# Experts stage: waits and issue order of the sync engine's weight and bias loads

A Trainium2 kernel in raw Bass, reviewed for correctness before it was run.

## The reference

~~~python
import numpy as np
import jax
import jax.numpy as jnp
def _softmax(x, axis=-1):
    return jax.nn.softmax(x, axis=axis)
def _gelu(x):
    return jax.nn.gelu(x, approximate=True)
def _silu(x):
    return jax.nn.silu(x)
def _sigmoid(x):
    return jax.nn.sigmoid(x)
def _layernorm(x, axis=-1, eps=1e-05):
    m = jnp.mean(x, axis=axis, keepdims=True)
    v = jnp.var(x, axis=axis, keepdims=True)
    return (x - m) / jnp.sqrt(v + eps)
def _scatter_add(tgt, idx, src, axis=0):
    return tgt.at[idx].add(src)
def _segment_sum(src, seg, n):
    return jax.ops.segment_sum(src, seg, n)
kernel_name = 'mk_hybrid_d1_jaxref_r4_9f74d3'
def setup_inputs(seed: int=0):
    np.random.seed(seed)
    _w = jnp.asarray
    def _L0_attn_a_setup():
        import jax, jax.numpy as jnp
        import numpy as np
        B, T, D = (2, 512, 256)
        H = 16
        DH = D // H
        EPS = 1e-06
        def _feature_map(x):
            return jax.nn.elu(x) + 1.0
        key = jax.random.key(seed)
        ks = jax.random.split(key, 9)
        s = 0.02
        return {'x': jax.random.normal(ks[0], (B, T, D), dtype=jnp.float32), 'Wq': jax.random.normal(ks[1], (D, D), dtype=jnp.float32) * s, 'bq': jnp.zeros((D,), dtype=jnp.float32), 'Wk': jax.random.normal(ks[2], (D, D), dtype=jnp.float32) * s, 'bk': jnp.zeros((D,), dtype=jnp.float32), 'Wv': jax.random.normal(ks[3], (D, D), dtype=jnp.float32) * s, 'bv': jnp.zeros((D,), dtype=jnp.float32), 'Wo': jax.random.normal(ks[4], (D, D), dtype=jnp.float32) * s, 'bo': jnp.zeros((D,), dtype=jnp.float32)}
    _L0_attn_a_in = _L0_attn_a_setup()
    def _L0_attn_b_setup():
        import jax, jax.numpy as jnp
        import numpy as np
        HEADS = 16
        NUM_LANDMARKS = 64
        PINV_ITERS = 6
        D_MODEL = 256
        def _moore_penrose_pinv(x, num_iters):
            m = x.shape[-1]
            I = jnp.eye(m, dtype=x.dtype)
            V = x
            for _ in range(num_iters):
                KV = x @ V
                V = 0.25 * V @ (13.0 * I - KV @ (15.0 * I - KV @ (7.0 * I - KV)))
            return V
        key = jax.random.key(seed)
        k1, k2, k3 = jax.random.split(key, 3)
        b, n, d = (4, 1024, D_MODEL)
        hidden_states = jax.random.normal(k1, (b, n, d), dtype=jnp.float32)
        Wqkv = jax.random.normal(k2, (d, 3 * d), dtype=jnp.float32) * 0.02
        bqkv = jnp.zeros((3 * d,), dtype=jnp.float32)
        Wout = jax.random.normal(k3, (d, d), dtype=jnp.float32) * 0.02
        bout = jnp.zeros((d,), dtype=jnp.float32)
        return {'hidden_states': hidden_states, 'Wqkv': Wqkv, 'bqkv': bqkv, 'Wout': Wout, 'bout': bout}
    _L0_attn_b_in = _L0_attn_b_setup()
    def _L0_ffn_setup():
        import math
        import jax, jax.numpy as jnp
        import numpy as np
        NUM_EXPERTS = 16
        TOP_K = 2
        CAPACITY_FACTOR = 1.25
        key = jax.random.key(seed)
        k1, k2, k3, k4 = jax.random.split(key, 4)
        d, dff, E = (256, 1024, NUM_EXPERTS)
        x = jax.random.normal(k1, (4, 512, d), dtype=jnp.float32)
        router_w = jax.random.normal(k2, (E, d), dtype=jnp.float32) * d ** (-0.5)
        router_b = jnp.zeros((E,), dtype=jnp.float32)
        w1 = jax.random.normal(k3, (E, d, dff), dtype=jnp.float32) * 0.02
        b1 = jnp.zeros((E, dff), dtype=jnp.float32)
        w2 = jax.random.normal(k4, (E, dff, d), dtype=jnp.float32) * 0.02
        b2 = jnp.zeros((E, d), dtype=jnp.float32)
        return {'x': x, 'router_w': router_w, 'router_b': router_b, 'w1': w1, 'b1': b1, 'w2': w2, 'b2': b2}
    _L0_ffn_in = _L0_ffn_setup()
    _d = {'L0_attn_a_x': _L0_attn_a_in['x'], 'L0_attn_a_Wq': _L0_attn_a_in['Wq'], 'L0_attn_a_bq': _L0_attn_a_in['bq'], 'L0_attn_a_Wk': _L0_attn_a_in['Wk'], 'L0_attn_a_bk': _L0_attn_a_in['bk'], 'L0_attn_a_Wv': _L0_attn_a_in['Wv'], 'L0_attn_a_bv': _L0_attn_a_in['bv'], 'L0_attn_a_Wo': _L0_attn_a_in['Wo'], 'L0_attn_a_bo': _L0_attn_a_in['bo'], 'L0_attn_b_Wqkv': _L0_attn_b_in['Wqkv'], 'L0_attn_b_bqkv': _L0_attn_b_in['bqkv'], 'L0_attn_b_Wout': _L0_attn_b_in['Wout'], 'L0_attn_b_bout': _L0_attn_b_in['bout'], 'L0_ffn_router_w': _L0_ffn_in['router_w'], 'L0_ffn_router_b': _L0_ffn_in['router_b'], 'L0_ffn_w1': _L0_ffn_in['w1'], 'L0_ffn_b1': _L0_ffn_in['b1'], 'L0_ffn_w2': _L0_ffn_in['w2'], 'L0_ffn_b2': _L0_ffn_in['b2']}
    _x0 = _d['L0_attn_a_x']
    _d['L0_attn_a_x'] = jax.random.normal(jax.random.fold_in(jax.random.key(seed), 1), (4, 1024, 256), dtype=_x0.dtype)
    del _x0
    return _d
def reference(L0_attn_a_x, L0_attn_a_Wq, L0_attn_a_bq, L0_attn_a_Wk, L0_attn_a_bk, L0_attn_a_Wv, L0_attn_a_bv, L0_attn_a_Wo, L0_attn_a_bo, L0_attn_b_Wqkv, L0_attn_b_bqkv, L0_attn_b_Wout, L0_attn_b_bout, L0_ffn_router_w, L0_ffn_router_b, L0_ffn_w1, L0_ffn_b1, L0_ffn_w2, L0_ffn_b2):
    def _L0_attn_a_ref(x, Wq, bq, Wk, bk, Wv, bv, Wo, bo):
        import jax, jax.numpy as jnp
        import numpy as np
        B, T, D = (2, 512, 256)
        H = 16
        DH = D // H
        EPS = 1e-06
        def _feature_map(x):
            return jax.nn.elu(x) + 1.0
        b, t, d = x.shape
        q = (x @ Wq.T + bq).reshape(b, t, H, DH).transpose(0, 2, 1, 3)
        k = (x @ Wk.T + bk).reshape(b, t, H, DH).transpose(0, 2, 1, 3)
        v = (x @ Wv.T + bv).reshape(b, t, H, DH).transpose(0, 2, 1, 3)
        q = _feature_map(q)
        k = _feature_map(k)
        kv = jnp.einsum('bhtd,bhte->bhtde', k, v)
        kv_cum = jnp.cumsum(kv, axis=2)
        numerator = jnp.einsum('bhtd,bhtde->bhte', q, kv_cum)
        k_cum = jnp.cumsum(k, axis=2)
        denominator = jnp.einsum('bhtd,bhtd->bht', q, k_cum)
        denominator = jnp.maximum(denominator, EPS)[..., None]
        out = numerator / denominator
        out = out.transpose(0, 2, 1, 3).reshape(b, t, d)
        return out @ Wo.T + bo
    def _L0_attn_b_ref(hidden_states, Wqkv, bqkv, Wout, bout):
        import jax, jax.numpy as jnp
        import numpy as np
        HEADS = 16
        NUM_LANDMARKS = 64
        PINV_ITERS = 6
        D_MODEL = 256
        def _moore_penrose_pinv(x, num_iters):
            m = x.shape[-1]
            I = jnp.eye(m, dtype=x.dtype)
            V = x
            for _ in range(num_iters):
                KV = x @ V
                V = 0.25 * V @ (13.0 * I - KV @ (15.0 * I - KV @ (7.0 * I - KV)))
            return V
        b, n, d = hidden_states.shape
        h, m = (HEADS, NUM_LANDMARKS)
        dh = d // h
        scale = 1.0 / np.sqrt(dh).astype(np.float32)
        l = n // m
        qkv = hidden_states @ Wqkv + bqkv
        q, k, v = jnp.split(qkv, 3, axis=-1)
        def to_heads(t):
            return t.reshape(b, n, h, dh).transpose(0, 2, 1, 3)
        q, k, v = (to_heads(q), to_heads(k), to_heads(v))
        q = q * scale
        q_l = q.reshape(b, h, m, l, dh).mean(axis=3)
        k_l = k.reshape(b, h, m, l, dh).mean(axis=3)
        sim1 = jnp.einsum('bhid,bhjd->bhij', q, k_l)
        sim2 = jnp.einsum('bhid,bhjd->bhij', q_l, k_l)
        sim3 = jnp.einsum('bhid,bhjd->bhij', q_l, k)
        attn1 = jax.nn.softmax(sim1, axis=-1)
        attn2 = jax.nn.softmax(sim2, axis=-1)
        attn3 = jax.nn.softmax(sim3, axis=-1)
        attn2_inv = _moore_penrose_pinv(attn2, PINV_ITERS)
        out = attn1 @ (attn2_inv @ (attn3 @ v))
        out = out.transpose(0, 2, 1, 3).reshape(b, n, d)
        out = out @ Wout + bout
        return out
    def _L0_ffn_ref(x, router_w, router_b, w1, b1, w2, b2):
        import math
        import jax, jax.numpy as jnp
        import numpy as np
        NUM_EXPERTS = 16
        TOP_K = 2
        CAPACITY_FACTOR = 1.25
        E, k = (NUM_EXPERTS, TOP_K)
        B, S, d = x.shape
        tokens = B * S
        capacity = max(1, int(math.ceil(CAPACITY_FACTOR * tokens * k / E)))
        x2d = x.reshape(tokens, d)
        logits = x2d @ router_w.T + router_b
        vals, idx = jax.lax.top_k(logits, k)
        gates = jax.nn.softmax(vals, axis=-1)
        flat_e = idx.reshape(-1)
        oh = (flat_e[:, None] == jnp.arange(E)[None, :]).astype(jnp.int32)
        pos = jnp.take_along_axis(jnp.cumsum(oh, axis=0) - 1, flat_e[:, None], axis=1)[:, 0]
        kept = pos < capacity
        kept2 = kept.reshape(tokens, k)
        denom = jnp.sum(gates * kept2, axis=-1, keepdims=True)
        gates = jnp.where(kept2, gates / (denom + 1e-09), 0.0)
        slot = flat_e * capacity + pos
        slot_safe = jnp.where(kept, slot, E * capacity)
        x_rep = jnp.repeat(x2d, k, axis=0)
        buf = jnp.zeros((E * capacity + 1, d), x.dtype).at[slot_safe].set(x_rep)
        packed = buf[:E * capacity].reshape(E, capacity, d)
        h = jax.nn.gelu(jnp.einsum('ecd,edf->ecf', packed, w1) + b1[:, None, :], approximate=False)
        expert_out = jnp.einsum('ecf,efd->ecd', h, w2) + b2[:, None, :]
        eflat = expert_out.reshape(E * capacity, d)
        gathered = eflat[jnp.clip(slot, 0, E * capacity - 1)]
        w = (gates.reshape(-1) * kept.astype(x.dtype))[:, None]
        out = (gathered * w).reshape(tokens, k, d).sum(axis=1)
        return out.reshape(B, S, d)
    x = L0_attn_a_x
    x = x + _L0_attn_a_ref(_layernorm(x, axis=-1), L0_attn_a_Wq, L0_attn_a_bq, L0_attn_a_Wk, L0_attn_a_bk, L0_attn_a_Wv, L0_attn_a_bv, L0_attn_a_Wo, L0_attn_a_bo)
    x = x + _L0_ffn_ref(_layernorm(x, axis=-1), L0_ffn_router_w, L0_ffn_router_b, L0_ffn_w1, L0_ffn_b1, L0_ffn_w2, L0_ffn_b2)
    x = x + _L0_attn_b_ref(_layernorm(x, axis=-1), L0_attn_b_Wqkv, L0_attn_b_bqkv, L0_attn_b_Wout, L0_attn_b_bout)
    x = x + _L0_ffn_ref(_layernorm(x, axis=-1), L0_ffn_router_w, L0_ffn_router_b, L0_ffn_w1, L0_ffn_b1, L0_ffn_w2, L0_ffn_b2)
    return x
_drawn_inputs = setup_inputs
def setup_inputs(seed=0):
    import zlib
    import numpy as np
    out = dict(_drawn_inputs(seed))
    spreads = {'L0_attn_a_bq': (0.0, 0.8),
     'L0_attn_a_bk': (0.0, 0.8),
     'L0_attn_a_bv': (0.0, 0.1),
     'L0_attn_a_bo': (0.0, 0.1),
     'L0_attn_b_bqkv': (0.0, 0.1),
     'L0_attn_b_bout': (0.0, 0.1),
     'L0_ffn_router_b': (0.0, 0.1),
     'L0_ffn_b1': (0.0, 0.1),
     'L0_ffn_b2': (0.0, 0.1)}
    factors = {'L0_attn_a_Wq': 8.0, 'L0_attn_a_Wk': 8.0, 'L0_attn_a_Wv': 3.839, 'L0_attn_b_Wqkv': 3.226}
    for name, (base, spread) in spreads.items():
        noise = np.random.default_rng([zlib.crc32(name.encode()), seed]).standard_normal(out[name].shape)
        drawn = base * np.exp(spread * noise) if base else spread * noise
        out[name] = jnp.asarray(drawn.astype(out[name].dtype))
    for name, factor in factors.items():
        out[name] = (out[name] * factor).astype(out[name].dtype)
    return out
~~~

## The kernel before

This version passed the check below.

Parts that the change does not touch are left out, as marked.

~~~python
from contextlib import ExitStack
import concourse.bass as bass
import numpy as np
from concourse import mybir
F32 = mybir.dt.float32
BF16 = mybir.dt.bfloat16
F32R = mybir.dt.float32r
I32 = mybir.dt.int32
ALU = mybir.AluOpType
ACT = mybir.ActivationFunctionType
AX_X = mybir.AxisListType.X
AX_XY = mybir.AxisListType.XY
P = 128
LN_EPS = 1e-5
DEN_EPS = 1e-6
C_IDENT = 0
C_CAUSAL = 128
C_HEAD8 = 256
C_BLOCK = 264
C_KEEP = 536
C_STRICT = 568
C_IOTA = 696
C_EYE7 = 712
C_TRASH = 904
C_WIDTH = 968
# ... lines 26 to 54 left out
class Buffers:
    def __init__(self, nc, stack):
        self.nc, self.stack = nc, stack
    def sb(self, name, shape, dt=F32):
        return self.stack.enter_context(self.nc.sbuf_tensor(name, shape, dt))
    def ps(self, name, shape=(P, 512), dt=F32):
        return self.stack.enter_context(self.nc.psum_tensor(name, list(shape), dt))
    def sem(self, name):
        return self.stack.enter_context(self.nc.semaphore(name))
# ... lines 64 to 70 left out
def linear_attention(nc, core, x_in, wqkT, wvT, woT, bqk, bv, bo, rwT, rb, logits):
    x, xn_all, cst, NT = core.x, core.xn, core.cst, core.NT
    NH, DH = 16, 16
    KD = 2
    LX, LA, LB, LC, LD = 0, 1, 2, 3, 4
    with ExitStack() as stack:
        B = Buffers(nc, stack)
# ... lines 78 to 148 left out
        N_LOADS = 9
        with nc.Block() as block:
            @block.sync
            def _(sp):
# ... lines 153 to 161 left out
                sp.dma_start(bias_qk[:, :], bqk.rearrange("(g p) -> p g", p=P), allow_slow_non_contiguous=True).then_inc(loaded, 16)
                sp.dma_start(bias_v[:, :], bv[None, :].to_broadcast([P, 256])).then_inc(loaded, 16)
                sp.dma_start(bias_o[:, :], bo[None, :].to_broadcast([P, 256])).then_inc(loaded, 16)
                sp.dma_start(bias_r[:, :], rb[None, :].to_broadcast([P, 16])).then_inc(loaded, 16)
                sp.wait_ge(zero_made, 1)
                slots = core.NE * core.CAP
                sp.dma_start(core.slots_dram[0:slots, :].rearrange("(p a b) d -> p a (b d)", p=P, b=10),
                             zero[:, :].unsqueeze(1).to_broadcast([P, slots // P // 10, 2560])).then_inc(core.zeroed, 16)
            @block.gpsimd
            def _(pool):
# ... lines 172 to 177 left out
                def step(it, par, live):
# ... lines 179 to 187 left out
                    if live(LA):
# ... lines 189 to 192 left out
                        for half in range(2):
                            ins = pool.tensor_tensor(
                                qbd[:, q, half, :, :],
                                phi[:, q, half:half + 1, :].to_broadcast([P, 8, P]),
                                cst[:, C_HEAD8:C_HEAD8 + 8].unsqueeze(2).to_broadcast([P, 8, P]), ALU.mult)
                        ins.then_inc(qbd_ready, 1)
                    if live(LC):
# ... lines 200 to 331 left out
            def _(dve):
# ... lines 333 to 343 left out
                def step(it, par, live):
                    if live(LX):
                        variance(x[:, it, :], stats[:, par, :], mv[:, par, :], ln_chain, 3 * it)
                    if live(LB):
                        i = it - LB
                        for g in range(4):
                            at_least(dve, s_psum, 4 * i + g + 1)
                            at_least(dve, o_psum, i)
                            dve.tensor_tensor(sc[:, 4 * g:4 * g + 4, :],
                                              b_s[g % 2][:, :].rearrange("p (h t) -> p h t", h=4),
                                              cst[:, C_CAUSAL:C_CAUSAL + P].unsqueeze(1).to_broadcast([P, 4, P]),
                                              ALU.mult).then_inc(s_ready, 1)
                    if live(LA):
# ... lines 357 to 379 left out
                    if live(LB):
# ... lines 381 to 388 left out
                        dve.tensor_tensor(o[:, q, :].rearrange("p (h e) -> p h e", h=NH), ops[:, :, 0:DH],
                                          rec[:, :].unsqueeze(2).to_broadcast([P, NH, DH]), ALU.mult).then_inc(o_ready, 1)
                    if live(LC):
                        i, q = it - LC, (par + LC) % 2
# ... lines 393 to 401 left out
                    if live(LB):
                        i, q = it - LB, (par + LB) % 2
                        keep = cst[:, bass.ds(i + C_KEEP, 1)]
                        at_least(dve, st_psum, i + 1)
                        dve.scalar_tensor_tensor(stmp[:, :], b_st[:, 0:272], keep, cst[:, C_BLOCK:C_BLOCK + 272],
                                                 ALU.mult, ALU.mult).then_inc(st_chain, 1)
                        at_least(dve, st_chain, i + 1)
                        dve.scalar_tensor_tensor(state[:, :, :].rearrange("p a b -> p (a b)"),
                                                 state[:, :, :].rearrange("p a b -> p (a b)"), keep, stmp[:, :],
                                                 ALU.mult, ALU.add).then_inc(st_ready, 1)
                pipeline(dve, NT, LD, step)
def route_and_dispatch(nc, core, logits, name, call):
    NT, NE, CAP = core.NT, core.NE, core.CAP
    SLOTS = NE * CAP
    cst, xn = core.cst, core.xn
    with ExitStack() as stack:
        B = Buffers(nc, stack)
        wide = [P, NT, NE]
        key = B.sb(name + "r_key", wide)
        eq = B.sb(name + "r_eq", wide)
        rest = B.sb(name + "r_rest", wide)
        hot = B.sb(name + "r_hot", [P, 2, NT, NE])
        hot_pad = B.sb(name + "r_hot_pad", [P, NE + NT * NE], BF16)
        hot_sum = hot_pad[:, NE:NE + NT * NE]
        strict = B.sb(name + "r_strict", [P, P], BF16)
        ones = B.sb(name + "r_ones", [P, P], BF16)
        top = B.sb(name + "r_top", [P, 2, NT])
        which = B.sb(name + "r_which", [P, 2, NT])
        pos = B.sb(name + "r_pos", [P, 2, NT])
        kept = B.sb(name + "r_kept", [P, 2, NT])
        gate = B.sb(name + "r_gate", [P, 2, NT])
        tmp = B.sb(name + "r_tmp", [P, 2, NT])
        total = B.sb(name + "r_total", [P, NT])
        scatter_at = B.sb(name + "r_scatter_at", [P, 2 * NT], I32)
        counts = core.bank[0]
        chain = core.shared.sem("r_chain")
        gap_ready = core.shared.sem("r_gap_ready")
        exp_ready = core.shared.sem("r_exp_ready")
        hot_ready = core.shared.sem("r_hot_ready")
        counts_psum = core.shared.sem("r_counts_psum")
        slots_ready = core.shared.sem("r_slots_ready")
        scattered = core.shared.sem("r_scattered")
        with nc.Block() as block:
            @block.vector
            def _(dve):
                CHAIN = 30
                n = [CHAIN * call]
                def link(ins):
                    n[0] += 1
                    ins.then_inc(chain, 1)
                    dve.wait_ge(chain, n[0])
                iota = cst[:, C_IOTA:C_IOTA + NE].unsqueeze(1).to_broadcast(wide)
                dve.tensor_copy(strict[:, :], cst[:, C_STRICT:C_STRICT + P])
                dve.memset(ones[:, :], 1.0)
                dve.memset(hot_pad[:, 0:NE], 0.0)
                scores = logits[:, :, :]
                for r in range(2):
                    link(dve.tensor_reduce(top[:, r, :], scores, AX_X, ALU.max))
                    link(dve.tensor_tensor(eq[:, :, :], scores, top[:, r, :].unsqueeze(2).to_broadcast(wide), ALU.is_equal))
                    link(dve.scalar_tensor_tensor(key[:, :, :], eq[:, :, :], -float(NE), iota, ALU.mult, ALU.add))
                    link(dve.tensor_reduce(which[:, r, :], key[:, :, :], AX_X, ALU.min))
                    link(dve.tensor_tensor(hot[:, r, :, :], key[:, :, :], which[:, r, :].unsqueeze(2).to_broadcast(wide), ALU.is_equal))
                    if r == 0:
                        link(dve.scalar_tensor_tensor(rest[:, :, :], hot[:, 0, :, :], -3.0e38, scores, ALU.mult, ALU.add))
                        scores = rest[:, :, :]
                link(dve.tensor_tensor(hot_sum.rearrange("p (t e) -> p t e", e=NE), hot[:, 0, :, :], hot[:, 1, :, :], ALU.add))
                dve.tensor_tensor(tmp[:, 0, :], top[:, 1, :], top[:, 0, :], ALU.subtract).then_inc(gap_ready, 1)
                dve.wait_ge(exp_ready, call + 1)
                link(dve.tensor_scalar(total[:, :], tmp[:, 1, :], 1.0, None, ALU.add))
                link(dve.reciprocal(gate[:, 0, :], total[:, :]))
                link(dve.tensor_tensor(gate[:, 1, :], gate[:, 0, :], tmp[:, 1, :], ALU.mult))
                dve.wait_ge(counts_psum, call + 1)
                for r in range(2):
                    link(dve.tensor_tensor(key[:, :, :], hot[:, r, :, :], counts[:, 0:NT * NE].rearrange("p (t e) -> p t e", e=NE), ALU.mult))
                    link(dve.tensor_reduce(pos[:, r, :], key[:, :, :], AX_X, ALU.add))
                link(dve.tensor_scalar(kept[:, :, :], pos[:, :, :], float(CAP), None, ALU.is_lt))
                link(dve.scalar_tensor_tensor(pos[:, :, :], which[:, :, :], float(CAP), pos[:, :, :], ALU.mult, ALU.add))
                trash = cst[:, C_TRASH:C_TRASH + 2 * NT].rearrange("p (r t) -> p r t", r=2)
                link(dve.tensor_tensor(tmp[:, :, :], pos[:, :, :], trash, ALU.subtract))
                link(dve.tensor_tensor(tmp[:, :, :], tmp[:, :, :], kept[:, :, :], ALU.mult))
                link(dve.tensor_tensor(tmp[:, :, :], tmp[:, :, :], trash, ALU.add))
                dve.tensor_scalar(scatter_at[:, :].rearrange("p (r t) -> p r t", r=2), tmp[:, :, :], float(SLOTS), None,
                                  ALU.add).then_inc(slots_ready, 1)
                link(dve.scalar_tensor_tensor(core.gather_at[:, :].rearrange("p (r t) -> p r t", r=2), pos[:, :, :],
                                              float(SLOTS), kept[:, :, :], ALU.add, ALU.mult))
                link(dve.tensor_tensor(gate[:, :, :], gate[:, :, :], kept[:, :, :], ALU.mult))
                link(dve.tensor_tensor(total[:, :], gate[:, 0, :], gate[:, 1, :], ALU.add))
                link(dve.tensor_scalar(total[:, :], total[:, :], 1e-9, None, ALU.add))
                link(dve.reciprocal(total[:, :], total[:, :]))
                link(dve.tensor_tensor(core.weight[:, :, :], gate[:, :, :], total[:, :].unsqueeze(1).to_broadcast([P, 2, NT]), ALU.mult))
                assert n[0] == CHAIN * (call + 1)
            @block.scalar
            def _(act):
                act.wait_ge(gap_ready, call + 1)
                act.activation(tmp[:, 1, :], tmp[:, 0, :], ACT.Exp).then_inc(exp_ready, 1)
            @block.tensor
            def _(pe):
                pe.wait_ge(gap_ready, call + 1)
                pe.matmul(counts[:, 0:NT * NE], strict[:, :], hot_sum, start=True, stop=False)
                for back in range(2, NT):
                    pe.matmul(counts[:, NE * back:NE * NT], ones[:, :], hot_pad[:, NE:NE + NE * (NT - back)],
                              start=False, stop=False, skip_group_check=True)
                pe.matmul(counts[:, 0:NE * NT], ones[:, :], hot_pad[:, 0:NE * NT], start=False, stop=True).then_inc(counts_psum, 1)
            @block.gpsimd
            def _(pool):
                pool.wait_ge(core.zeroed, 16)
                pool.wait_ge(slots_ready, call + 1)
                for j in range(2 * NT):
                    pool.indirect_dma_start(
                        out=core.slots_dram[:, :], out_offset=bass.IndirectOffsetOnAxis(ap=scatter_at[:, j:j + 1], axis=0),
                        in_=xn[:, j % NT, :], in_offset=None).then_inc(scattered, 16)
                pool.wait_ge(scattered, 16 * 2 * NT * (call + 1))
def experts(nc, core, w1, b1, w2, b2, name, call):
    NE, CAP = core.NE, core.CAP
    D, F = w1.shape[1], w1.shape[2]
    KD, KF, TS = D // P, F // P, CAP // P
    HALF = CAP // 2
    LT, LM = 0, 1
    BEFORE = NE * call
    with ExitStack() as stack:
        B = Buffers(nc, stack)
        w1b = B.sb(name + "e_w1", [P, KD, F])
        w1_high = B.sb(name + "e_w1_high", [P, KD, F], F32R)
        w1_low = B.sb(name + "e_w1_low", [P, KD, F], F32R)
        w2b = B.sb(name + "e_w2", [P, KF, D])
        w2_high = B.sb(name + "e_w2_high", [P, KF, D], F32R)
        w2_low = B.sb(name + "e_w2_low", [P, KF, D], F32R)
        b1b = B.sb(name + "e_b1", [P, 2, KF])
        b2b = B.sb(name + "e_b2", [P, 2, D])
        tok = B.sb(name + "e_tok", [P, 2, TS, D])
        tokT_high = B.sb(name + "e_tokT_high", [P, 2, KD, CAP], F32R)
        tokT_low = B.sb(name + "e_tokT_low", [P, 2, KD, CAP], F32R)
        RING = 4
        h = B.sb(name + "e_h", [P, RING, CAP])
        hT_high = B.sb(name + "e_hT_high", [P, KF, CAP], F32R)
        hT_low = B.sb(name + "e_hT_low", [P, KF, CAP], F32R)
        y = B.sb(name + "e_y", [P, 2, TS, D])
        psum, bank = core.psum, core.bank
        w1_loaded = core.shared.sem("e_w1_loaded")
        w2_loaded = core.shared.sem("e_w2_loaded")
        tok_loaded = [core.shared.sem(f"e_tok_loaded{u}") for u in range(2)]
        w1_halved = core.shared.sem("e_w1_halved")
        w1_split = core.shared.sem("e_w1_split")
        w2_halved = core.shared.sem("e_w2_halved")
        w2_split = core.shared.sem("e_w2_split")
        tokT_psum = core.shared.sem("e_tokT_psum")
        tokT_chain = core.shared.sem("e_tokT_chain")
        tokT_ready = core.shared.sem("e_tokT_ready")
        h_psum = core.shared.sem("e_h_psum")
        h_made = core.shared.sem("e_h_made")
        h_high = core.shared.sem("e_h_high")
        h_split = core.shared.sem("e_h_split")
        y_psum = core.shared.sem("e_y_psum")
        y_ready = core.shared.sem("e_y_ready")
        y_stored = [core.shared.sem(f"e_y_stored{u}") for u in range(2)]
        ident = core.cst[:, C_IDENT:C_IDENT + P]
        T_AFTER = [1, 3, 5]
        T_GROUPS = [(6, [(0, 0, 4)]), (7, [(1, 0, 4)]), (6, [(0, 4, TS - 4), (1, 4, TS - 4)])]
        def turns(eng, depth, step):
            first = 2
            for it in range(first):
                step(it, it % 2, it // 2, lambda lag, it=it: 0 <= it - lag < NE)
            with eng.Fori(first // 2, NE // 2) as turn:
                for u in range(2):
                    step(2 * turn + u, u, turn, lambda lag: True)
            for it in range(NE, NE + depth):
                step(it, it % 2, it // 2, lambda lag, it=it: 0 <= it - lag < NE)
        with nc.Block() as block:
            @block.sync
            def _(sp):
                def step(it, u, turn, live):
                    if live(0):
                        e, g = it, it + BEFORE
                        at_least(sp, tokT_psum, 3 * (g - 1))
                        sp.dma_start(tok[:, u, :, :], core.slots_dram[bass.ds(e * CAP, CAP), :].rearrange("(p t) d -> p t d", t=TS)).then_inc(tok_loaded[u], 16)
                        at_least(sp, h_made, KF * (g - 1))
                        at_least(sp, w1_split, g)
                        sp.dma_start(w1b[:, :, :], w1[bass.ds(e, 1), :, :].rearrange("o (k p) f -> p (o k) f", p=P)).then_inc(w1_loaded, 16)
                        sp.dma_start(b1b[:, u, :], b1[bass.ds(e, 1), :, :].rearrange("o p c -> (o p) c")).then_inc(w1_loaded, 16)
                        at_least(sp, y_ready, TS * (g - 1))
                        at_least(sp, w2_split, g)
                        sp.dma_start(w2b[:, :, :], w2[bass.ds(e, 1), :, :].rearrange("o (c p) d -> p (o c) d", p=P)).then_inc(w2_loaded, 16)
                        sp.dma_start(b2b[:, u, :], b2[bass.ds(e, 1), :].to_broadcast([P, D])).then_inc(w2_loaded, 16)
                    if live(2):
                        e, g = it - 2, it - 2 + BEFORE
                        at_least(sp, y_ready, TS * (g + 1))
                        sp.dma_start(core.expert_out[bass.ds(e * CAP, CAP), :].rearrange("(p t) d -> p t d", t=TS), y[:, u, :, :]).then_inc(y_stored[u], 16)
                turns(sp, 2, step)
                for u in range(2):
                    sp.wait_ge(y_stored[u], 16 * (NE // 2) * (call + 1))
            @block.gpsimd
            def _(pool):
                def step(it, u, turn, live):
                    e, g = it, it + BEFORE
                    pool.wait_ge(w1_halved, g + 1)
                    pool.tensor_tensor(w1_low[:, :, :], w1b[:, :, :], w1_high[:, :, :].bitcast(F32), ALU.subtract).then_inc(w1_split, 1)
                    pool.wait_ge(w2_halved, g + 1)
                    pool.tensor_tensor(w2_low[:, :, :], w2b[:, :, :], w2_high[:, :, :].bitcast(F32), ALU.subtract).then_inc(w2_split, 1)
                turns(pool, 0, step)
            @block.tensor
            def _(pe):
                def transposes(g, u, turn, n):
                    b, runs = T_GROUPS[n]
                    if n == 0:
                        pe.wait_ge(tok_loaded[u], 16 * ((turn + BEFORE // 2) + 1))
                    at_least(pe, tokT_ready, 3 * g + n - 1 if n != 1 else 3 * g - 1)
                    at = 0
                    for k, t0, m in runs:
                        for t in range(t0, t0 + m):
                            ins = pe.transpose(bank[b][:, at:at + P], tok[:, u, t, P * k:P * k + P], ident)
                            at += P
                    ins.then_inc(tokT_psum, 1)
                def step(it, u, turn, live):
                    if not live(LM):
                        for n in range(3):
                            transposes(it + BEFORE, u, turn, n)
                        return
                    e, g, v = it - LM, it - LM + BEFORE, 1 - u
                    pe.wait_ge(w1_split, g + 1)
                    pe.wait_ge(tokT_ready, 3 * (g + 1))
                    for c in range(KF):
                        at_least(pe, h_made, KF * g + c - 1)
                        f = slice(P * c, P * c + P)
                        for half in range(2):
                            s = slice(HALF * half, HALF * half + HALF)
                            for k in range(KD):
                                out = bank[2 * (c % 2) + half][:, 0:HALF]
                                high, low = w1_high[:, k, f], w1_low[:, k, f]
                                pe.matmul(out, high, tokT_high[:, v, k, s], start=(k == 0), stop=False)
                                pe.matmul(out, high, tokT_low[:, v, k, s], start=False, stop=False)
                                ins = pe.matmul(out, low, tokT_high[:, v, k, s], start=False, stop=(k == KD - 1))
                        ins.then_inc(h_psum, 1)
                        if live(LT) and c in T_AFTER:
                            transposes(it + BEFORE, u, turn, T_AFTER.index(c))
                    pe.wait_ge(w2_split, g + 1)
                    def product(t, chunks):
                        s = slice(P * t, P * t + P)
                        for c in chunks:
                            if t == 0 or c == KF - 1:
                                pe.wait_ge(h_split, KF * g + c + 1)
                            out = bank[4 + t % 2][:, 0:D]
                            high, low = hT_high[:, c, s], hT_low[:, c, s]
                            pe.matmul(out, high, w2_high[:, c, :], start=(c == 0), stop=False)
                            pe.matmul(out, high, w2_low[:, c, :], start=False, stop=False)
                            ins = pe.matmul(out, low, w2_high[:, c, :], start=False, stop=(c == KF - 1))
                        return ins
                    at_least(pe, y_ready, TS * g)
                    for t in range(2):
                        product(t, range(KF - 1))
                    for t in range(2):
                        product(t, [KF - 1]).then_inc(y_psum, 1)
                    for t in range(2, TS):
                        at_least(pe, y_ready, TS * g + t - 1)
                        product(t, range(KF)).then_inc(y_psum, 1)
                turns(pe, 1, step)
            @block.scalar
            def _(act):
                def step(it, u, turn, live):
                    if live(LM):
                        e, g, v = it - LM, it - LM + BEFORE, 1 - u
                        act.wait_ge(w2_loaded, 32 * (g + 1))
                        at_least(act, y_psum, TS * g)
                        act.activation(w2_high[:, :, :], w2b[:, :, :], ACT.Copy).then_inc(w2_halved, 1)
                        for c in range(KF + 1):
                            if c < KF:
                                act.wait_ge(h_psum, KF * g + c + 1)
                                at_least(act, h_split, KF * g + c - RING + 1)
                                act.activation(h[:, c % RING, :].rearrange("p (a b) -> p a b", a=2), psum[:, 2 * (c % 2):2 * (c % 2) + 2, 0:HALF],
                                               ACT.Gelu, bias=b1b[:, v, c:c + 1]).then_inc(h_made, 1)
                            if c >= 1:
                                act.wait_ge(h_made, KF * g + c)
                                act.activation(hT_high[:, c - 1, :], h[:, (c - 1) % RING, :], ACT.Copy).then_inc(h_high, 1)
                    if live(0):
                        e, g = it, it + BEFORE
                        act.wait_ge(w1_loaded, 32 * (g + 1))
                        at_least(act, h_psum, KF * g)
                        act.activation(w1_high[:, :, :], w1b[:, :, :], ACT.Copy).then_inc(w1_halved, 1)
                turns(act, 1, step)
            @block.vector
            def _(dve):
                def transposed(g, u, n):
                    b, runs = T_GROUPS[n]
                    dve.wait_ge(tokT_psum, 3 * g + n + 1)
                    k0, t0, m = runs[0]
                    if len(runs) == 1:
                        at, src = (slice(None), u, k0, slice(P * t0, P * (t0 + m))), bank[b][:, 0:P * m]
                    else:
                        at = (slice(None), u, slice(None), slice(P * t0, P * (t0 + m)))
                        src = bank[b][:, 0:KD * P * m].rearrange("p (k s) -> p k s", k=KD)
                    dve.tensor_copy(tokT_high[at], src).then_inc(tokT_chain, 1)
                    dve.wait_ge(tokT_chain, 3 * g + n + 1)
                    dve.tensor_tensor(tokT_low[at], src, tokT_high[at].bitcast(F32), ALU.subtract).then_inc(tokT_ready, 1)
                def step(it, u, turn, live):
                    if not live(LM):
                        for n in range(3):
                            transposed(it + BEFORE, u, n)
                    else:
                        e, g = it - LM, it - LM + BEFORE
                        for c in range(KF):
                            dve.wait_ge(h_high, KF * g + c + 1)
                            dve.tensor_tensor(hT_low[:, c, :], h[:, c % RING, :], hT_high[:, c, :].bitcast(F32), ALU.subtract).then_inc(h_split, 1)
                            if live(LT) and c in T_AFTER:
                                transposed(it + BEFORE, u, T_AFTER.index(c))
                    if live(LM):
                        e, g, v = it - LM, it - LM + BEFORE, 1 - u
                        before = turn - 1 if u == 0 else turn
                        at_least(dve, y_stored[v], 16 * (before + BEFORE // 2))
                        for t in range(TS):
                            dve.wait_ge(y_psum, TS * g + t + 1)
                            dve.tensor_tensor(y[:, v, t, :], bank[4 + t % 2][:, 0:D], b2b[:, v, :], ALU.add).then_inc(y_ready, 1)
                turns(dve, 1, step)
def combine(nc, core, out, name, call):
    NT, x = core.NT, core.x
    R = 4
    with ExitStack() as stack:
        B = Buffers(nc, stack)
        rows = B.sb(name + "c_rows", [P, R, 2, 256])
        fetched = [core.shared.sem(f"c_fetched{u}") for u in range(R)]
        added = core.shared.sem("c_added")
        stored = core.shared.sem("c_stored")
        with nc.Block() as block:
            @block.gpsimd
            def _(pool):
                for i in range(NT):
                    if i >= R:
                        pool.wait_ge(added, 2 * (i - R + 1) + 2 * NT * call)
                    for r in range(2):
                        pool.indirect_dma_start(
                            out=rows[:, i % R, r, :], out_offset=None, in_=core.expert_out[:, :],
                            in_offset=bass.IndirectOffsetOnAxis(ap=core.gather_at[:, r * NT + i:r * NT + i + 1], axis=0),
                        ).then_inc(fetched[i % R], 16)
            @block.vector
            def _(dve):
                with dve.Fori(0, NT // R) as turn:
                    for u in range(R):
                        i = R * turn + u
                        dve.wait_ge(fetched[u], 32 * (turn + 1 + NT // R * call))
                        for r in range(2):
                            if r == 1:
                                dve.wait_ge(added, 2 * i + 1 + 2 * NT * call)
                            dve.scalar_tensor_tensor(x[:, i, :], rows[:, u, r, :], core.weight[:, r, bass.ds(i, 1)], x[:, i, :],
                                                     ALU.mult, ALU.add).then_inc(added, 1)
            if out is not None:
                @block.sync
                def _(sp):
                    with sp.Fori(0, NT // R) as turn:
                        sp.wait_ge(added, 2 * R * (turn + 1) + 2 * NT * call)
                        sp.dma_start(out[bass.ds(turn * R * P, R * P), :].rearrange("(t p) d -> p t d", p=P),
                                     x[:, bass.ds(turn * R, R), :]).then_inc(stored, 16)
                    sp.wait_ge(stored, 16 * (NT // R))
def nystrom_attention(nc, core, wqkT, wvT, woT, bqk, bv, bo, rwT, rb, logits):
    x, xn_all, cst, NT = core.x, core.xn, core.cst, core.NT
    KD, BT = 2, 8
    NB = NT // BT
    PR = 8
    ITERS = 6
    SIM1, SIM2, SIM3 = 1.0 / 64, 1.0 / 1024, 1.0 / 64
    with ExitStack() as stack:
        B = Buffers(nc, stack)
# ... lines 761 to 817 left out
        S = {name: B.sem("n_" + name) for name in names}
        ident = cst[:, C_IDENT:C_IDENT + P]
        eye = [cst[:, C_EYE7 + 64 * n:C_EYE7 + 64 * n + 64].unsqueeze(1).to_broadcast([P, 4, 64]) for n in range(3)]
        TOP, LOW = slice(0, 64), slice(64, P)
        X_PER, Y_PER = 1 + 3 * ITERS - 1, 1 + ITERS
# ... lines 823 to 854 left out
        with nc.Block() as block:
            @block.sync
            def _(sp):
                for dst, src in ((wqk, wqkT), (wv, wvT), (wo, woT), (rw, rwT)):
                    sp.dma_start(dst[:, :, :], src.rearrange("(k p) n -> p k n", p=P)).then_inc(S["loaded"], 16)
                sp.dma_start(bias_qk[:, :], bqk.rearrange("(g p) -> p g", p=P), allow_slow_non_contiguous=True).then_inc(S["loaded"], 16)
                sp.dma_start(bias_v[:, :], bv[None, :].to_broadcast([P, 256])).then_inc(S["loaded"], 16)
                sp.dma_start(bias_o[:, :], bo[None, :].to_broadcast([P, 256])).then_inc(S["loaded"], 16)
                sp.dma_start(bias_r[:, :], rb[None, :].to_broadcast([P, 16])).then_inc(S["loaded"], 16)
            @block.gpsimd
            def _(pool):
# ... lines 866 to 875 left out
                def pairs(b):
# ... lines 877 to 879 left out
                    for k in range(KD):
                        ins = pool.tensor_tensor(k_blk[:, k, :, :], k_sum[:, k:k + 1, :].to_broadcast([P, 8, 64]),
                                                 cst[:, C_HEAD8:C_HEAD8 + 8].unsqueeze(2).to_broadcast([P, 8, 64]), ALU.mult)
                    ins.then_inc(S["k_blk_ready"], 1)
                    pool.tensor_copy(qT[:, :, :], q_next[:, :, :]).then_inc(S["q_moved"], 1)
# ... lines 885 to 1116 left out
            def _(dve):
# ... lines 1118 to 1145 left out
                def pairs(b):
                    dve.wait_ge(S["sums_ready"], 2 * BT * b + 2 * BT)
                    at_least(dve, S["s3_psum"], PR * b)
                    for k in range(KD):
                        ins = dve.tensor_tensor(q_blk[:, k, :, :], q_sum[:, k:k + 1, :].to_broadcast([P, 8, 64]),
                                                cst[:, C_HEAD8:C_HEAD8 + 8].unsqueeze(2).to_broadcast([P, 8, 64]), ALU.mult)
                    ins.then_inc(S["q_blk_ready"], 1)
                    s2_ps = bank[7][:, :].rearrange("p (a c) -> p a c", a=PR)
                    dve.wait_ge(S["s2_psum"], b + 1)
                    dve.tensor_reduce(max2[:, :], s2_ps, AX_X, ALU.max).then_inc(S["s2_chain"], 1)
                    dve.wait_ge(S["s2_chain"], 3 * b + 1)
                    dve.tensor_tensor(s2[:, :, :], s2_ps, max2[:, :].unsqueeze(2).to_broadcast([P, PR, 64]), ALU.subtract).then_inc(S["s2_shifted"], 1)
                    for step in range(PR + 1):
                        if step < PR:
# ... lines 1160 to 1170 left out
                        if step == 2:
# ... lines 1172 to 1175 left out
                            dve.wait_ge(S["s2_chain"], 3 * b + 3)
                            rec2 = max2[:, :].unsqueeze(2).to_broadcast([P, PR, 64])
                            dve.tensor_tensor(pw[:, :, 0:64], s2[:, :, :], rec2, ALU.mult)
                            dve.tensor_tensor(p_blk[TOP, :, 0:64], s2[TOP, :, :], rec2[TOP], ALU.mult)
# ... lines 1180 to 1184 left out
                    b3 = bank[6][:, 0:256].rearrange("p (a c) -> p a c", a=PR)
                    r3 = rec3[:, :].unsqueeze(2).to_broadcast([P, PR, 16])
                    dve.tensor_tensor(pw[TOP, :, 64:80], b3[TOP, :, 0:16], r3[TOP], ALU.mult)
                    dve.tensor_tensor(pw[LOW, :, 64:80], b3[LOW, :, 16:32], r3[LOW], ALU.mult).then_inc(S["w_ready"], 1)
# ... lines 1189 to 1210 left out
                def rows(b):
                    for step in range(BT + 3):
                        if step < BT:
                            for half in range(2):
# ... lines 1215 to 1219 left out
                                at_least(dve, S["e1_ready"], 2 * BT * b + max(2 * step + half - 1, 0))
                                dve.tensor_tensor(s1[:, half, :, :], s_ps, max1[:, half, :].unsqueeze(2).to_broadcast([P, 8, 64]),
                                                  ALU.subtract).then_inc(S["s1_shifted"], 1)
                        if 0 <= step - 1 < BT:
# ... lines 1224 to 1235 left out
                        if 0 <= step - 1 < BT:
# ... lines 1237 to 1242 left out
                            dve.tensor_tensor(o[:, u, :].rearrange("p (h e) -> p h e", h=16), ops[:, :, 0:16],
                                              den[:, :].unsqueeze(2).to_broadcast([P, 16, 16]), ALU.mult).then_inc(S["o_ready"], 1)
                        if 0 <= step - 2 < BT:
                            i, u = BT * b + step - 2, step % 2
# ... lines 1247 to 1257 left out
def build_program(nc, a, out):
    with ExitStack() as stack:
        B = Buffers(nc, stack)
# ... lines 1261 to 1272 left out
        core.slots_dram = nc.dram_tensor("slots_dram", [slots + spare, 256], F32, kind="Internal").ap()
        core.expert_out = nc.dram_tensor("expert_out", [slots, 256], F32, kind="Internal").ap()
        core.zeroed = B.sem("zeroed")
        core.shared = Shared(B)
        with ExitStack() as tokens:
# ... lines 1278 to 1280 left out
            route_and_dispatch(nc, core, logits, "f_", 0)
        experts(nc, core, a["w1"], a["b1"], a["w2"], a["b2"], "f_", 0)
        combine(nc, core, None, "f_", 0)
        with ExitStack() as tokens:
# ... lines 1285 to 1287 left out
            route_and_dispatch(nc, core, logits, "g_", 1)
        experts(nc, core, a["w1"], a["b1"], a["w2"], a["b2"], "g_", 1)
        combine(nc, core, out, "g_", 1)
def kernel(**inputs):
# ... lines 1292 to 1295 left out
    arrays = {
# ... lines 1297 to 1308 left out
        "w2": z["ffn_w2"],
        "b2": z["ffn_b2"],
        "n_wqk": wqkv[:, :512],
        "n_wv": wqkv[:, 512:],
# ... lines 1313 to 1319 left out
    aps = {k: nc.dram_tensor("in_" + k, v.shape, mybir.dt.from_np(v.dtype), kind="ExternalInput").ap() for k, v in arrays.items()}
    out = nc.dram_tensor("out", [4096, 256], F32, kind="ExternalOutput").ap()
# ... lines 1322 to 1325 left out
~~~

## The change

The change trims the sync engine's load sequence in `experts`. It drops the wait on `h_made` before the `w1b` and `b1b` loads, because `w1_split` already stands behind the same ScalarE work. It also issues the small `b2b` broadcast as soon as its slot is free under `y_ready`, so that only the large `w2b` load waits for `w2_split`. The aim is fewer waits on the queue and an earlier start for the bias.

~~~diff
--- before.py
+++ after.py
@@ -573,16 +573,15 @@
                     if live(0):
                         e, g = it, it + BEFORE
                         at_least(sp, tokT_psum, 3 * (g - 1))
                         sp.dma_start(tok[:, u, :, :], core.slots_dram[bass.ds(e * CAP, CAP), :].rearrange("(p t) d -> p t d", t=TS)).then_inc(tok_loaded[u], 16)
-                        at_least(sp, h_made, KF * (g - 1))
                         at_least(sp, w1_split, g)
                         sp.dma_start(w1b[:, :, :], w1[bass.ds(e, 1), :, :].rearrange("o (k p) f -> p (o k) f", p=P)).then_inc(w1_loaded, 16)
                         sp.dma_start(b1b[:, u, :], b1[bass.ds(e, 1), :, :].rearrange("o p c -> (o p) c")).then_inc(w1_loaded, 16)
                         at_least(sp, y_ready, TS * (g - 1))
+                        sp.dma_start(b2b[:, u, :], b2[bass.ds(e, 1), :].to_broadcast([P, D])).then_inc(w2_loaded, 16)
                         at_least(sp, w2_split, g)
                         sp.dma_start(w2b[:, :, :], w2[bass.ds(e, 1), :, :].rearrange("o (c p) d -> p (o c) d", p=P)).then_inc(w2_loaded, 16)
-                        sp.dma_start(b2b[:, u, :], b2[bass.ds(e, 1), :].to_broadcast([P, D])).then_inc(w2_loaded, 16)
                     if live(2):
                         e, g = it - 2, it - 2 + BEFORE
                         at_least(sp, y_ready, TS * (g + 1))
                         sp.dma_start(core.expert_out[bass.ds(e * CAP, CAP), :].rearrange("(p t) d -> p t d", t=TS), y[:, u, :, :]).then_inc(y_stored[u], 16)
~~~

## The check

The check is the build for the chip, then a run in the instruction-level simulator with its race detector on. The run must end, and the outputs must be finite and agree with the reference within bounds. The ways it can end:

A. it passes
B. a data race: two accesses to the same memory (SBUF, PSUM or DRAM) that nothing orders, a PSUM bank conflict among them
C. a semaphore race: a wait that different increments can meet, or an increment or clear that is not ordered with a wait and can change what the wait sees
D. deadlock or hang: instructions wait on each other for ever, whether the build finds the cycle, the simulator stops, or the run times out
E. NaN or inf turns up in an output or on the way
F. wrong values: finite, but they differ from the reference by more than the check allows
G. a read of memory that was never written or still holds another tile's data, or an access out of bounds
H. the build refuses the kernel: no space, an operand or instruction that the hardware rules do not allow, or a check of the builder such as low-precision accumulation
I. the chip stops the program with an error

## The review, before the run

Numbers: KF = 8, TS = 5, NE = 16. Each `w2_loaded` round has two DMAs of 16, and ScalarE waits for `32 * (g + 1)`.

**`b1b` after the dropped wait: safe.**
- Slot u is last read by the Gelus of expert g-2.
- The load still follows `at_least(sp, w1_split, g)`. That needs the Pool's `w1_low` of g-1, which needs `w1_halved` >= g, which is ScalarE's `w1_high` copy in its step g-1.
- In that step ScalarE first runs all of expert g-2. Its last pass, c = KF, waits for `h_made` at `KF * (g - 1)`.
- So every Gelu has completed before the copy. The dropped wait was implied, by semaphores and not only by queue order.

**`w1b` and `w1_loaded`: safe.** Both loads follow `w1_split` >= g. ScalarE had then passed `w1_loaded` >= 32g, so no two rounds overlap.

**`b2b` data: safe on overwrite.** Slot u is last read by the adds of expert g-2. `at_least(sp, y_ready, TS * (g - 1))` still stands before the load.

**`w2b` overwrite: safe.** `w2_split` >= g still precedes it. That covers both ScalarE's and the Pool's reads of g-1.

**Deadlock:** no wait was added, and the remaining waits keep their order. No new cycle arises.

**Shapes and numerics:** the access patterns are unchanged.

**`w2_loaded`: the place that deserves the least trust.**
- Before the change, both DMAs of round g followed `w2_split` >= g. That count needs the Pool's `w2_low` of g-1, hence `w2_halved` >= g, hence ScalarE past `w2_loaded` >= 32g. Round g-1 had landed and been waited for before round g could add anything.
- Now `b2b` of round g is issued before that wait. Its predecessors are `tokT_psum` >= 3(g-1), `w1_split` >= g and `y_ready` >= 5(g-1).
- `w1_split` >= g reaches back to the end of ScalarE's step g-1, where the last `w2_loaded` wait passed was 32(g-1). ScalarE waits for 32g at the start of step g. `y_ready` and `tokT_psum` speak only of experts up to g-2.
- Nothing therefore orders `b2b` of g after the landing of `w2b` of g-1, or after ScalarE's wait for it.

Worked at g = 1, first call, in the static prologue:
- Step 0 issues `b2b`(0) for 16 and `w2b`(0), a 1 MiB load, for 16.
- In step 1, `y_ready` and `tokT_psum` have threshold 0, so only `w1_split` >= 1 holds back `b2b`(1).
- ScalarE's `act.wait_ge(w2_loaded, 32 * (g + 1))` for g = 0 wants 32. `b2b`(0) + `w2b`(0) gives 32, and so does `b2b`(0) + `b2b`(1) with `w2b`(0) still in flight.
- In the second case `w2_high` would copy an incomplete `w2b`. The same pattern recurs at every later g within a call, with 32(g-1) as the base.

Being on one sync queue does not help. The Trainium skill's DMA page says completion is not FIFO per issuing engine, and warns of exactly this filling of a count when two in-flight DMAs share a semaphore. The rest of the kernel respects this: `tok_loaded`, `y_stored` and `fetched` are split by slot wherever rounds can overlap.

In simulated time `w2b` probably lands first: at g = 1 there is a ScalarE copy and a Pool subtract in between, and later most of an expert. Wrong values are therefore unlikely. The detector should object to the missing order, and `w2_loaded` is where it lies. A separate semaphore for `b2b`, or its old place after the `w2_split` wait, would restore the order.

Chances: A 15%, B 8%, C 72%, D 1%, E 1%, F 2%, G 1%, H 0%, I 0%.

Forecast: C

## The result

The version failed with a semaphore race.

~~~text
SemaphoreRace: SP (I-1643) increments semaphore 145:e_w2_loaded from 32 to 48 and is not ordered after Activation (I-2891)'s wait for it >= 32, which can be met by SP (I-1637) (incremented it to 16), SP (I-1638) (incremented it to 32) and also by SP (I-1638) (incremented it to 32) and this update: on hardware the wait may pass after either.
~~~

## The repair

A later version passed the same check. Against the failing version:

~~~diff
--- before.py
+++ after.py
@@ -533,18 +533,19 @@
         tokT_low = B.sb(name + "e_tokT_low", [P, 2, KD, CAP], F32R)
         RING = 4
         h = B.sb(name + "e_h", [P, RING, CAP])
         hT_high = B.sb(name + "e_hT_high", [P, KF, CAP], F32R)
         hT_low = B.sb(name + "e_hT_low", [P, KF, CAP], F32R)
         y = B.sb(name + "e_y", [P, 2, TS, D])
         psum, bank = core.psum, core.bank
         w1_loaded = core.shared.sem("e_w1_loaded")
         w2_loaded = core.shared.sem("e_w2_loaded")
+        b2_loaded = [core.shared.sem(f"e_b2_loaded{u}") for u in range(2)]
         tok_loaded = [core.shared.sem(f"e_tok_loaded{u}") for u in range(2)]
         w1_halved = core.shared.sem("e_w1_halved")
         w1_split = core.shared.sem("e_w1_split")
         w2_halved = core.shared.sem("e_w2_halved")
         w2_split = core.shared.sem("e_w2_split")
         tokT_psum = core.shared.sem("e_tokT_psum")
         tokT_chain = core.shared.sem("e_tokT_chain")
         tokT_ready = core.shared.sem("e_tokT_ready")
         h_psum = core.shared.sem("e_h_psum")
@@ -572,19 +573,19 @@
                 def step(it, u, turn, live):
                     if live(0):
                         e, g = it, it + BEFORE
                         at_least(sp, tokT_psum, 3 * (g - 1))
                         sp.dma_start(tok[:, u, :, :], core.slots_dram[bass.ds(e * CAP, CAP), :].rearrange("(p t) d -> p t d", t=TS)).then_inc(tok_loaded[u], 16)
                         at_least(sp, w1_split, g)
                         sp.dma_start(w1b[:, :, :], w1[bass.ds(e, 1), :, :].rearrange("o (k p) f -> p (o k) f", p=P)).then_inc(w1_loaded, 16)
                         sp.dma_start(b1b[:, u, :], b1[bass.ds(e, 1), :, :].rearrange("o p c -> (o p) c")).then_inc(w1_loaded, 16)
                         at_least(sp, y_ready, TS * (g - 1))
-                        sp.dma_start(b2b[:, u, :], b2[bass.ds(e, 1), :].to_broadcast([P, D])).then_inc(w2_loaded, 16)
+                        sp.dma_start(b2b[:, u, :], b2[bass.ds(e, 1), :].to_broadcast([P, D])).then_inc(b2_loaded[u], 16)
                         at_least(sp, w2_split, g)
                         sp.dma_start(w2b[:, :, :], w2[bass.ds(e, 1), :, :].rearrange("o (c p) d -> p (o c) d", p=P)).then_inc(w2_loaded, 16)
                     if live(2):
                         e, g = it - 2, it - 2 + BEFORE
                         at_least(sp, y_ready, TS * (g + 1))
                         sp.dma_start(core.expert_out[bass.ds(e * CAP, CAP), :].rearrange("(p t) d -> p t d", t=TS), y[:, u, :, :]).then_inc(y_stored[u], 16)
                 turns(sp, 2, step)
                 for u in range(2):
                     sp.wait_ge(y_stored[u], 16 * (NE // 2) * (call + 1))
@@ -652,19 +653,19 @@
                     for t in range(2, TS):
                         at_least(pe, y_ready, TS * g + t - 1)
                         product(t, range(KF)).then_inc(y_psum, 1)
                 turns(pe, 1, step)
             @block.scalar
             def _(act):
                 def step(it, u, turn, live):
                     if live(LM):
                         e, g, v = it - LM, it - LM + BEFORE, 1 - u
-                        act.wait_ge(w2_loaded, 32 * (g + 1))
+                        act.wait_ge(w2_loaded, 16 * (g + 1))
                         at_least(act, y_psum, TS * g)
                         act.activation(w2_high[:, :, :], w2b[:, :, :], ACT.Copy).then_inc(w2_halved, 1)
                         for c in range(KF + 1):
                             if c < KF:
                                 act.wait_ge(h_psum, KF * g + c + 1)
                                 at_least(act, h_split, KF * g + c - RING + 1)
                                 act.activation(h[:, c % RING, :].rearrange("p (a b) -> p a b", a=2), psum[:, 2 * (c % 2):2 * (c % 2) + 2, 0:HALF],
                                                ACT.Gelu, bias=b1b[:, v, c:c + 1]).then_inc(h_made, 1)
                             if c >= 1:
@@ -699,18 +700,19 @@
                         for c in range(KF):
                             dve.wait_ge(h_high, KF * g + c + 1)
                             dve.tensor_tensor(hT_low[:, c, :], h[:, c % RING, :], hT_high[:, c, :].bitcast(F32), ALU.subtract).then_inc(h_split, 1)
                             if live(LT) and c in T_AFTER:
                                 transposed(it + BEFORE, u, T_AFTER.index(c))
                     if live(LM):
                         e, g, v = it - LM, it - LM + BEFORE, 1 - u
                         before = turn - 1 if u == 0 else turn
                         at_least(dve, y_stored[v], 16 * (before + BEFORE // 2))
+                        dve.wait_ge(b2_loaded[v], 16 * (before + 1 + BEFORE // 2))
                         for t in range(TS):
                             dve.wait_ge(y_psum, TS * g + t + 1)
                             dve.tensor_tensor(y[:, v, t, :], bank[4 + t % 2][:, 0:D], b2b[:, v, :], ALU.add).then_inc(y_ready, 1)
                 turns(dve, 1, step)
 def combine(nc, core, out, name, call):
     NT, x = core.NT, core.x
     R = 4
     with ExitStack() as stack:
         B = Buffers(nc, stack)
~~~

## Which parts matter

Each of these was run through the same check:

- only the part of the repair at lines 542 to 542 (from `tok_loaded = [core.shared.sem(f"e_tok_loaded{u}") for u in range(2)]`) of the failing version: failed with a semaphore race, as before
- only the part of the repair at lines 661 to 661 (from `act.wait_ge(w2_loaded, 32 * (g + 1))`) of the failing version: failed with a semaphore race ("SemaphoreRace: Activation (I-2891) waits for semaphore $145 e_w2_loaded >= 16, which can be met by SP (I-1637) (incremented it to 16) and also by SP (I-1638) (incremented it to 32): on hardware the wait may pass after either.")
- the repair without its part at lines 581 to 581 (from `sp.dma_start(b2b[:, u, :], b2[bass.ds(e, 1), :].to_broadcast([P, D])).`) of the failing version: failed with a semaphore race ("SemaphoreRace: Activation (I-2891) waits for semaphore $145 e_w2_loaded >= 16, which can be met by SP (I-1637) (incremented it to 16) and also by SP (I-1638) (incremented it to 32): on hardware the wait may pass after either.")
- the repair without its part at lines 661 to 661 (from `act.wait_ge(w2_loaded, 32 * (g + 1))`) of the failing version: deadlocked ("DeadlockException: Deadlock detected! / simulate(): machine quiescent with 64 timeline(s) still parked — deadlock: /   core 0 I-11255: parked on DeviceAcquire { device: Engine { engine: Activation, component: WAIT_STAGE }, role: OTHER, parts: DeviceParts { mask: 65535, mode: 0 } }")
- the repair without its part at lines 708 to 708 (from `for t in range(TS):`) of the failing version: passed the check

## Why

**The fault.** It is the new place of one line in the SP step. The failing version issues

`sp.dma_start(b2b[:, u, :], b2[bass.ds(e, 1), :].to_broadcast([P, D])).then_inc(w2_loaded, 16)`

before `at_least(sp, w2_split, g)`, while the `w2b` load after that wait still increments the same semaphore.

In the version before, both increments of round g stood behind `w2_split` >= g. The Pool gives that count only after `w2_halved` >= g, and ScalarE gives that only after `act.wait_ge(w2_loaded, 32 * (g + 1))` for expert g-1. So no round could add to `w2_loaded` until ScalarE had finished waiting for the round before.

**How the message arises.**
- In code order the increments are `b2b`(0), `w2b`(0), then `b2b`(1). These bring the semaphore to 16, 32 and 48, so the update "from 32 to 48" is `b2b`(1).
- Ahead of `b2b`(1), the thresholds on `tokT_psum` and `y_ready` are 0. Only `w1_split` >= 1 holds it.
- `w1_split` >= 1 follows ScalarE's `w1_high` copy in its step 0. ScalarE's first wait for `w2_loaded` >= 32 comes later, in step 1.
- Nothing orders `b2b`(1) after that wait, so any two of the three loads can meet 32. The tool names I-1638 plus the new update. If numbers follow code order, that pair leaves out `b2b`(0).

**The repair.**
- Line 581 moves `b2b` to `b2_loaded[u]`. `w2_loaded` then has one increment per expert, issued behind `w2_split` >= g and so after ScalarE's previous wait. The missing order is supplied; the check is not merely silenced.
- Line 661 lowers ScalarE's threshold to `16 * (g + 1)` to match.
- Line 542 only declares the semaphores; alone it changes nothing.

The runs show that 581 and 661 need each other. With 661 but without 581, a wait for 16 "can be met by SP (I-1637)" or by I-1638, the two loads of one round.

With 581 but without 661 the run deadlocks. In code order, SP's step 1 stands at `at_least(sp, w2_split, g)` before `w2b`(1). The Pool's step 0 stands at `pool.wait_ge(w2_halved, g + 1)`. ScalarE's step 1 stands at its wait for 32, before the `w2_high` copy. ScalarE waits for a second 16, SP holds that load back for the Pool, and the Pool waits for ScalarE's copy. The cycle is read from the code; the tool text shows only a parked Activation wait stage.

Line 708 (`dve.wait_ge(b2_loaded[v], ...)`) has no part in curing the race, since the repair passes without it. It does replace a cover that 581 takes away. Before, a full `w2_loaded` also stood for the arrival of `b2b`, through ScalarE and TensorE to VectorE. Without 708 nothing waits on `b2b`'s own semaphore.

**Nothing to do with it.** The dropped `h_made` wait stays dropped in the passing repair. The early position of `b2b` also stays; the shared count made it a fault.

**Not settled.** Why the data-race check accepts the repair without 708 is not shown. Moving `b2b` back behind the `w2_split` wait, with `h_made` still dropped, should also pass (not run).

## On a chip

It could do harm: the Trainium skill's DMA page says completion is not FIFO per issuing engine, and that two DMAs in flight on one semaphore can fill a count before the earlier one has landed. ScalarE could then copy a partly loaded `w2b`. By the code the next `b2b` stands behind a ScalarE copy and a Pool subtract, so it would need a slow first load; no chip run is shown.

## The review in hindsight

The review was right. The step that decided it was tracing which `w2_loaded` wait ScalarE had passed by the time each predecessor of `b2b` was met: "`w1_split` >= g reaches back to the end of ScalarE's step g-1, where the last `w2_loaded` wait passed was 32(g-1)". Working g = 1 then named `b2b`(1), which in code order makes the update that the tool reported. It also closed the dropped `h_made` wait correctly, and the repair keeps it dropped.

One gap is real. The entry "`b2b` data: safe on overwrite" looks at reuse of the slot and not at arrival. VectorE had no wait of its own for `b2b`; it relied on `w2_loaded` being full. The review worked only the pair that leaves out `w2b`(0), while the tool's pair, read in code order, leaves out `b2b`(0). Its suggested separate semaphore also needs ScalarE's threshold halved, without which the run deadlocks.

## What to carry to other kernels

When a DMA moves ahead of a wait, ask whether that wait also kept its semaphore's rounds apart. List every increment that can be issued before the consumer passes its wait, and see whether another subset reaches the threshold.
When a load gets its own semaphore, change the old threshold in the same edit; here leaving it at 32 deadlocked. Give the readers of the moved data their own wait, even where the check passes without it, because by the Trainium skill's DMA page queue order does not show that data has landed.
